# A change to a kernel

A Trainium2 kernel in raw Bass. Each change is traced through the code before it is run; then its result is given, and at the end why.

## The inputs

From the reference program:

~~~python
kernel_name = 'mk_hybrid_d1_jaxref_r8_11f4c0'
~~~

The reference program's inputs, by name, type and shape:

~~~text
L0_attn_a_x: float32 [1, 2048, 128]
L0_attn_a_qkv_w: float32 [384, 128]
L0_attn_a_qkv_b: float32 [384]
L0_attn_a_kn_g: float32 [8]
L0_attn_a_kn_b: float32 [8]
L0_attn_a_vn_g: float32 [8]
L0_attn_a_vn_b: float32 [8]
L0_attn_a_temperature: float32 [16, 1, 1]
L0_attn_a_attn_bias: float32 [16, 8, 8]
L0_attn_a_p1_w: float32 [128, 128]
L0_attn_a_p1_b: float32 [128]
L0_attn_a_p2_w: float32 [128, 128]
L0_attn_a_p2_b: float32 [128]
L0_attn_b_W_w: float32 [3072, 128]
L0_attn_b_W_b: float32 [3072]
L0_attn_b_out_w: float32 [128, 1024]
L0_attn_b_out_b: float32 [128]
L0_ffn_w_gate: int32 [384, 128]
L0_ffn_w_up: int32 [384, 128]
L0_ffn_w_down: int32 [128, 384]
~~~

## The kernel

This version passes the check below. Parts that the changes do not touch are left out, as marked.

~~~python
import math
from contextlib import ExitStack
import concourse.bass as bass
from concourse import mybir
F32 = mybir.dt.float32
F32R = mybir.dt.float32r
F16 = mybir.dt.float16
I32 = mybir.dt.int32
ALU = mybir.AluOpType
ACT = mybir.ActivationFunctionType
AX = mybir.AxisListType.X
P = 128
EPS = 1e-5
BLK = 512
DH = 64
HD = 8
VW = 2 * DH + 1
LAG = 3
RING = 4
P_SCALE = math.log(32.0)
V_LIMIT = 2.0 ** 13
PAIR = 64
HEAD = 32
ROT = 6
MAX_FROM = 5
SIDE = 3
SHIFT_AT = 29
H_RING = 5
LOW_DVE = (2, 29)
def aux_jobs(p, last):
    v, parity = p % HEAD, (p // HEAD + 1) % 2
    jobs = []
    for b in range(4):
        if p % PAIR == (HEAD + 8 * b + 12) % PAIR:
            jobs.append(("turn", b))
        if p % PAIR == (HEAD + 8 * b + 13) % PAIR:
            jobs.append(("out", b))
    if last and p >= HEAD:
        return jobs
    if v < 2:
        jobs += [("proj", parity, 2 * v), ("proj", parity, 2 * v + 1)]
    if MAX_FROM <= v < SHIFT_AT:
        n = sum(SIDE - len(aux_jobs(p - v + u + PAIR, True)) for u in range(MAX_FROM, v))
        jobs = [("max", parity, k) for k in range(n, min(64, n + SIDE - len(jobs)))] + jobs
    if v == SHIFT_AT:
        jobs.append(("shift", parity))
    return jobs
def max_operands(n):
    return (n // 2, n % 2) if n < 16 else (8 + (n - 16) // 2, n % 2) if n < 32 else ((n - 32) // 2, 2 + n % 2)
def low_on_dve(p, last):
    if last and HEAD <= p:
        return p % 3 == 1
    return p % HEAD in LOW_DVE
def block_program(nc, a):
    T = a["xT"].shape[1]
    C = P
    NT, NB = T // P, T // BLK
    H2 = a["wkq"].shape[0]
    NP = H2 // 2
    FH = a["wd"].shape[0] // P
    assert T == 2048 and a["xT"].shape[0] == C and H2 * DH == 1024 and FH == 3
    with ExitStack() as ctx:
        def sb(name, shape, dt=F32):
            return ctx.enter_context(nc.sbuf_tensor(name, shape, dt))
        def sem(name):
            return ctx.enter_context(nc.semaphore(name))
        ps = ctx.enter_context(nc.psum_tensor("ps", [P, 8, BLK], F32))
        s_ps = ps[:, 0:4, :].rearrange("p (r k) n -> p r k n", r=2)
        o_ps = ps[:, 4:6, :]
        def aux_bank(m, first=False):
            return 4 + m % 4 if first else 6 + m % 2
        xT = sb("xT_sb", [P, T])
# ... lines 73 to 80 left out
        k2 = [sb(f"k2_{i}", [P, T], F32R) for i in range(2)]
# ... lines 82 to 98 left out
        o_raw = sb("o_raw", [P, 2, 2, VW])
        o_sb = sb("o_sb", [P, NT, 2 * DH])
        oT = sb("oT", [P, BLK])
        v_unscale = sb("v_unscale", [P, NP])
        y_bias = sb("y_bias", [P, 1])
# ... lines 104 to 106 left out
        v_scale = sb("v_scale", [P, NP])
        room = v_flat[:].bitcast(F32)
        at = [0]
        def carve(n):
            at[0] += n
            assert at[0] <= room.shape[1]
            return room[:, at[0] - n:at[0]]
        kv = carve(NT * 256).rearrange("p (t n) -> p t n", n=256)
        kv_sq = carve(2048).rearrange("p (r n) -> p r n", r=2)
        qT, attT, hT = carve(T), carve(T), carve(T)
        w_a = carve(5 * P)
        rows = carve(4 * HD + 256)
        gb8 = rows[:, 0:4 * HD].rearrange("p (s n) -> p s n", n=HD)
        wkv, wkv_b = w_a[:, 0:256], rows[:, 4 * HD:]
        wq, p1w, p2w = (w_a[:, 256 + i * P:256 + (i + 1) * P] for i in range(3))
        wkv_mean = carve(64)
        mask = carve(P)
        gamma, beta = carve(256), carve(256)
        kv_rstd = carve(4 * 128).rearrange("p (u n) -> p u n", u=4)
        kv_bd, kv_bias = carve(P), carve(P)
        ff_w = carve(3 * FH * P)
        ff_s, ff_h = (room[:, i * BLK:(i + 2) * BLK].rearrange("p (r n) -> p r n", r=2) for i in (0, 2))
        wv = p_hi[:].rearrange("p r n -> p (r n)").bitcast(F32)[:, 0:1024].rearrange("p (j c) -> p j c", c=C)
        wv_sq = p_hi[:].rearrange("p r n -> p (r n)").bitcast(F32)[:, 1024:2048].rearrange("p (j c) -> p j c", c=C)
        ints, w32 = (ff_w.bitcast(t).rearrange("p (j c) -> p j c", c=P) for t in (I32, F32))
        w_hi, w_lo = (w[:, 0:3 * FH * P].rearrange("p (j c) -> p j c", c=P) for w in (k1[0], q1[0]))
        def h_parts(i):
            r = i % H_RING
            if r == 4:
                return k1[0][:, 3 * BLK:], q1[0][:, 3 * BLK:]
            return k2[0][:, r * BLK:(r + 1) * BLK], q2[0][:, r * BLK:(r + 1) * BLK]
        xn_hi, xn_lo = k1[1], q1[1]
        wv_hi, wv_lo = q2[1][:, 0:2 * BLK], q2[1][:, 2 * BLK:4 * BLK]
        woT = o_sb[:].rearrange("p t n -> p (t n)")[:, 1024:2048].rearrange("p (j c) -> p j c", c=C)
        ln_sq = p32[:, :, 0:BLK]
        ln_std = p32[:, 0, BLK:2 * BLK]
        v32 = p32[:].rearrange("p r n -> p (r n)").rearrange("p (s n) -> p s n", n=BLK)
        def f32(ap):
            return ap.bitcast(F32)
# ... lines 146 to 148 left out
        dve_step = sem("dve_step")
        centred, squared, averaged, rooted, inverted, spread_std, normed = (
            sem(n) for n in ("centred", "squared", "averaged", "rooted", "inverted", "spread_std", "normed"))
        kv_done, kv_moved, kv_squared, kv_summed, kv_rooted, kv_scaled, kv_gamma, kv_ready = (
            sem(n) for n in ("kv_done", "kv_moved", "kv_squared", "kv_summed", "kv_rooted", "kv_scaled",
                             "kv_gamma", "kv_ready"))
        zeros_done, eps_ready = sem("zeros_done"), sem("eps_ready")
        gamma_ready, q_done, q_moved, kvprod_done, kv_bd_ready = (
            sem(n) for n in ("gamma_ready", "q_done", "q_moved", "kvprod_done", "kv_bd_ready"))
        att_done, att_moved, p1_done, gelu_done, p2_done, x_new = (
            sem(n) for n in ("att_done", "att_moved", "p1_done", "gelu_done", "p2_done", "x_new"))
        w32_ready, w_hi_ready, w_lo_ready, gu_done, silu_done, h_done, h_hi_done, h_lo_done, down_done = (
            sem(n) for n in ("w32_ready", "w_hi_ready", "w_lo_ready", "gu_done", "silu_done", "h_done", "h_hi_done", "h_lo_done",
                             "down_done"))
        xn_hi_done, xn_lo_done = sem("xn_hi_done"), sem("xn_lo_done")
        v_summed, v_rooted, wv_scaled, wv_turned, wv_ready, v_done, v_moved, v_lo_done, ones_done = (
            sem(n) for n in ("v_summed", "v_rooted", "wv_scaled", "wv_turned", "wv_ready", "v_done",
                             "v_moved", "v_lo_done", "ones_done"))
# ... lines 167 to 179 left out
        AUX_PAIR = sum(len(aux_jobs(p, False)) for p in range(ROT, ROT + PAIR))
        def first_jobs(p):
            return [j for j in aux_jobs(p, False) if j[0] in ("proj", "max", "shift")]
        PROLOGUE = [j for p in range(ROT) for j in first_jobs(p)]
        AUX_FIRST = NB + 4 * NT + 1
        assert AUX_PAIR % 2 == 0
        def aux_before(p, last, first=False):
            if first:
                return AUX_FIRST + sum(len(first_jobs(q)) for q in range(p))
            return AUX_FIRST + len(PROLOGUE) + sum(len(aux_jobs(q, last)) for q in range(ROT, p))
        def low_count(p, last, dve):
            return sum(low_on_dve(q % PAIR, last) == dve for q in range(p + 1))
        LOW_PAIR = {dve: low_count(PAIR - 1, False, dve) for dve in (True, False)}
        block = ctx.enter_context(nc.Block())
        @block.sync
        def _(sp):
            for b in range(NB):
                sp.dma_start(xT[:, b * BLK:(b + 1) * BLK], a["xT"][:, b * BLK:(b + 1) * BLK]).then_inc(x_in[b], 16)
            sp.dma_start(w_a, a["w_a"]).then_inc(a_in, 16)
            sp.dma_start(rows, a["rows"].rearrange("(o n) -> o n", o=1).broadcast_to([P, 4 * HD + 256])
                         ).then_inc(a_in, 16)
            sp.dma_start(mask, a["mask"]).then_inc(a_in, 16)
            def load_ff():
                sp.dma_start(ints[:, 0:2 * FH, :], a["wgu"]).then_inc(ff_in, 16)
                sp.dma_start(ints[:, 2 * FH:3 * FH, :], a["wd"].rearrange("(j p) d -> p j d", p=P)).then_inc(ff_in, 16)
            load_ff()
            def load_w(i, n):
                sp.dma_start(wkq[i][:], a["wkq"][bass.ds(n, 1), :, :].rearrange("o c m -> (o c) m")
                             ).then_inc(w_in[i], 16)
                sp.dma_start(bkq[i][:], a["bkq"][bass.ds(n, 1), :].rearrange("o (m u) -> (o m) u", u=1)
                             ).then_inc(w_in[i], 16)
            def load_v(i, n):
                sp.dma_start(v_head[i][:].rearrange("p t v -> p (t v)"),
                             v_all[:, bass.ds(n, 1), :, :].rearrange("p o t v -> p (o t v)")).then_inc(v_in[i], 16)
            def load_wo(g):
                sp.dma_start(wo[:], a["woT"][bass.ds(g * P, P), :]).then_inc(wo_in, 16)
                sp.dma_start(unscale[:], v_unscale[:, bass.ds(g, 1)]).then_inc(wo_in, 16)
            def spread(i, n, half):
                cols = slice(half * T // 2, (half + 1) * T // 2)
                sp.wait_ge(kq_split, n * 2 + half + 1)
                sp.dma_start(f32(q1[i][0:DH, cols]), f32(k1[i][DH:P, cols])).then_inc(spread_hi, 16)
                sp.dma_start(f32(q1[i][DH:P, cols]), f32(k1[i][DH:P, cols])).then_inc(spread_hi, 16)
                sp.dma_start(f32(k2[i][DH:P, cols]), f32(k1[i][0:DH, cols])).then_inc(spread_hi, 16)
                sp.wait_ge(spread_hi, n * 96 + half * 48 + 48)
                sp.dma_start(f32(k1[i][DH:P, cols]), f32(q2[i][0:DH, cols])).then_inc(spread_lo[half], 16)
            def place_shift(i, n):
                sp.wait_ge(shift_ready, n + 1)
                for half in range(2):
                    sp.wait_ge(spread_lo[half], n * 16 + 16)
                sp.dma_start(f32(q2[i][0:1, :]).rearrange("o (t n) -> o t n", t=NT), f32(shift[:])).then_inc(shift_in, 16)
# ... lines 230 to 234 left out
            sp.wait_ge(v_lo_done, 2 * NT)
            sp.wait_ge(ones_done, 3)
            load_v(0, 0)
            load_v(1, 1)
# ... lines 239 to 265 left out
            for b in range(NB):
                sp.wait_ge(x_new, 2 * NB + b + 1)
                sp.dma_start(a["out"][:, b * BLK:(b + 1) * BLK], xT[:, b * BLK:(b + 1) * BLK]).then_inc(stored, 16)
            sp.wait_ge(stored, 16 * NB)
        @block.tensor
        def _(pe):
            def cols(b):
                return slice(b * BLK, (b + 1) * BLK)
            def layernorm(k, x_ready):
                def average(b):
                    pe.wait_ge(squared, NB * k + b + 1)
                    pe.matmul(ps[32 * b:32 * b + 32, 7, :], mean[:, 0:32], ln_sq[:, b, :], start=True, stop=True
                              ).then_inc(averaged, 1)
                for b in range(NB):
                    pe.wait_ge(*x_ready(b))
                    pe.matmul(ps[:, b, :], centre, xT[:, cols(b)], start=True, stop=True).then_inc(centred, 1)
                    if b:
                        average(b - 1)
                average(NB - 1)
                for _ in range(5):
                    pe.matmul(ps[:, 4, :], centre, xT[:, cols(0)], start=True, stop=True)
                pe.wait_ge(inverted, k + 1)
                for b in range(NB):
                    pe.matmul(ps[:, 4 + b, :], first_row[32 * b:32 * b + 32, :], ln_std[32 * b:32 * b + 32, :],
                              start=True, stop=True).then_inc(spread_std, 1)
            def product(out, a_hi, a_lo, b_hi, b_lo, start=True, stop=True):
                pe.matmul(out, a_hi, b_hi, start=start, stop=False)
                pe.matmul(out, a_lo, b_hi, start=False, stop=False)
                return pe.matmul(out, a_hi, b_lo, start=False, stop=stop)
            def swiglu(f, k):
                n = NB * FH
                def down(b):
                    pe.wait_ge(h_lo_done, n * f + FH * (b + 1))
                    for j in range(FH):
                        w = 2 * FH + j
                        last = product(ps[:, b, :], w_hi[:, w, :], w_lo[:, w, :], *h_parts(FH * b + j),
                                       start=(j == 0), stop=(j == FH - 1))
                    last.then_inc(down_done, 1)
                pe.wait_ge(w_lo_ready, f + 1)
                for i in range(n):
                    b, j = divmod(i, FH)
                    pe.wait_ge(normed, NB * k + (2 if i == 0 else NB))
                    if j == 0:
                        pe.wait_ge(xn_lo_done, NB * (k - 1) + b + 1)
                    if i >= 2:
                        pe.wait_ge(h_done, n * f + i - 1)
                    bank = 4 + 2 * (i % 2)
                    product(ps[:, bank, :], w_hi[:, j, :], w_lo[:, j, :], xn_hi[:, cols(b)], xn_lo[:, cols(b)])
                    product(ps[:, bank + 1, :], w_hi[:, FH + j, :], w_lo[:, FH + j, :], xn_hi[:, cols(b)],
                            xn_lo[:, cols(b)]).then_inc(gu_done, 1)
                    if j == 1 and b:
                        down(b - 1)
                down(NB - 1)
            pe.wait_ge(const_in, 16)
            layernorm(0, lambda b: (x_in[b], 16))
            pe.wait_ge(gamma_ready, 1)
            for u in range(4):
                pe.wait_ge(normed, 2 if u == 0 else NB)
                for t in range(4 * u, 4 * u + 4):
                    last = pe.matmul(ps[:, t // 2, (t % 2) * 256:(t % 2) * 256 + 256], xnT[:, t * P:(t + 1) * P],
                                     wkv, start=True, stop=True, skip_group_check=True)
                last.then_inc(kv_done, 1)
# ... lines 328 to 341 left out
            last.then_inc(kvprod_done, 1)
            pe.wait_ge(kv_bd_ready, 1)
            pe.wait_ge(wv_ready, 1)
            for s in range(NB + 2):
                if s < NB:
                    pe.wait_ge(q_moved, s + 1)
                    pe.matmul(ps[:, s, :], kv_bd, qT[:, cols(s)], start=True, stop=True).then_inc(att_done, 1)
                if 1 <= s <= NB:
                    pe.wait_ge(att_moved, s)
                    pe.matmul(ps[:, 3 + s, :], p1w, attT[:, cols(s - 1)], start=True, stop=True).then_inc(p1_done, 1)
                if s >= 2:
                    pe.wait_ge(gelu_done, s - 1)
                    pe.matmul(ps[:, s - 2, :], p2w, hT[:, cols(s - 2)], start=True, stop=True).then_inc(p2_done, 1)
            layernorm(1, lambda b: (x_new, b + 1))
            swiglu(0, 1)
            layernorm(2, lambda b: (x_new, NB + b + 1))
            def aux(job, bank):
                out = ps[:, bank, :]
                kind, i = job[0], job[1]
                if kind == "proj":
                    return pe.matmul(out, wkq[i][:], xnT[:, cols(job[2])], start=True, stop=True)
                if kind == "max":
                    t, kb = max_operands(job[2])
                    return pe.matmul(out, q1[i][:, t * P:(t + 1) * P], k1[i][:, cols(kb)], start=True, stop=True)
                if kind == "shift":
                    return pe.transpose(out[0:NT, 0:P], neg_max[:], ident)
                if kind == "turn":
                    for t in range(4):
                        last = pe.transpose(out[:, t * P:(t + 1) * P], o_sb[:, 4 * i + t, :], ident)
                    return last
                return pe.matmul(out, wo[:], oT[:], start=True, stop=True)
            def scores(p, kt):
                i, (qb, kp) = p // HEAD % 2, divmod(p % HEAD, 8)
                k = slice((2 * kp + kt) * P, (2 * kp + kt + 1) * P)
                out = s_ps[:, p % 2, kt, :]
                pe.matmul(out, k1[i][:, k], q1[i][:, cols(qb)], start=True, stop=False)
                last = pe.matmul(out, k2[i][:, k], q2[i][:, cols(qb)], start=False, stop=True)
                if kt == 1:
                    last.then_inc(scores_done, 1)
            def times_v(p):
                i, v = p // HEAD % 2, p % HEAD
                for kt in range(2):
                    k = 2 * (v % 8) + kt
                    for t in range(4):
                        at0 = (t % 2) * VW
                        w = slice(kt * BLK + t * P, kt * BLK + (t + 1) * P)
                        pe.matmul(o_ps[:, t // 2, at0:at0 + VW], p_hi[:, p % RING, w], v_head[i][:, k, :],
                                  start=(k == 0 and t % 2 == 0), stop=False, skip_group_check=True)
# ... lines 390 to 392 left out
                last.then_inc(pv_done, 1)
            pe.wait_ge(normed, 3 * NB)
            pe.wait_ge(w_in[0], 32)
            for b in range(NB):
                aux(("proj", 0, b), aux_bank(b, True)).then_inc(aux_done, 1)
            def first_max(n):
                if n == 0:
                    pe.wait_ge(spread_lo[0], 16)
                if n == 16:
                    pe.wait_ge(spread_lo[1], 16)
                pe.wait_ge(aux_used, NB + n - 3)
                aux(("max", 0, n), aux_bank(NB + n, True)).then_inc(aux_done, 1)
            AHEAD, WITH = 6, 3
            for i in range(2 * NT):
# ... lines 407 to 411 left out
                tile, w = slice(t * P, (t + 1) * P), slice(half * BLK, (half + 1) * BLK)
                product(ps[:, i % 4, :], xn_hi[:, tile], xn_lo[:, tile], wv_hi[:, w], wv_lo[:, w]).then_inc(v_done, 1)
                n = WITH * (i - AHEAD)
                for k in range(max(n, 0), min(n + WITH, 4 * NT)):
# ... lines 416 to 419 left out
            def tick(g, p, last, first=False):
# ... lines 421 to 424 left out
                def side(k):
# ... lines 426 to 439 left out
                    after_turn = job[0] == "out" and k == 0 and len(jobs) < 3
                    pe.wait_ge(aux_used, m if after_turn else m - 1)
                    aux(job, aux_bank(done + k)).then_inc(aux_done, 1)
                first_side = len(jobs) - 3
# ... lines 444 to 459 left out
                if with_v:
# ... lines 461 to 464 left out
                    owner = low_on_dve(q % PAIR, last)
                    pe.wait_ge(lo_dve if owner else lo_pool, g * LOW_PAIR[owner] + low_count(q, last, owner))
                    times_v(q)
                assert len(jobs) <= 3
# ... lines 469 to 473 left out
            for p in range(ROT, ROT + PAIR):
                tick(NP - 1, p, True)
            layernorm(3, lambda b: (aux_used, (NP - 1) * AUX_PAIR + aux_before(ROT + PAIR, True)))
            swiglu(1, 3)
        @block.scalar
        def _(act):
            act.dma_start(consts[:], a["consts"]).then_inc(const_in, 16)
            act.dma_start(wv, a["wv"].rearrange("(j p) c -> p j c", p=P)).then_inc(vw_in, 16)
            act.dma_start(columns[:], a["columns"]).then_inc(bias_in, 16)
            act.dma_start(woT, a["woT"].rearrange("(j p) d -> p j d", p=P)).then_inc(bias_in, 16)
            def cols(b):
                return slice(b * BLK, (b + 1) * BLK)
            def load_table(f):
                nc.scalar.activation(idle[:], eps[:], f)
            def layernorm(k):
                if k:
                    load_table(ACT.Sqrt)
                for b in range(NB):
                    act.wait_ge(centred, NB * k + b + 1)
                    nc.scalar.activation(ln_sq[:, b, :], ps[:, b, :], ACT.Square).then_inc(squared, 1)
                act.wait_ge(averaged, NB * k + NB)
                if k == 0:
                    act.wait_ge(eps_ready, 1)
                nc.scalar.activation(ln_std, ps[:, 7, :], ACT.Sqrt, bias=eps[:]).then_inc(rooted, 1)
                for b in range(NB) if k else ():
                    act.wait_ge(normed, NB * k + b + 1)
                    nc.scalar.activation(xn_hi[:, cols(b)], xnT[:, cols(b)], ACT.Copy).then_inc(xn_hi_done, 1)
            def swiglu(f):
                n = NB * FH
                for i in range(n + 1):
                    if i < n:
                        act.wait_ge(gu_done, n * f + i + 1)
                        if i >= 2:
                            act.wait_ge(h_done, n * f + i - 1)
                        nc.scalar.activation(ff_s[:, i % 2, :], ps[:, 4 + 2 * (i % 2), :], ACT.Silu
                                             ).then_inc(silu_done, 1)
                    if i >= 1:
                        act.wait_ge(h_done, n * f + i)
                        if i > H_RING:
                            act.wait_ge(down_done, NB * f + (i - 1 - H_RING) // FH + 1)
                        nc.scalar.activation(h_parts(i - 1)[0], ff_h[:, (i - 1) % 2, :], ACT.Copy
                                             ).then_inc(h_hi_done, 1)
            act.wait_ge(v_summed, 1)
            nc.scalar.activation(v_norm[:], v_norm[:], ACT.Sqrt, scale=float(C)).then_inc(v_rooted, 1)
            layernorm(0)
            for u in range(4):
                act.wait_ge(kv_moved, u + 1)
                if u >= 2:
                    act.wait_ge(kv_summed, u - 1)
                nc.scalar.activation(kv_sq[:, u % 2, :], kv[:, 4 * u:4 * u + 4, :].rearrange("p t n -> p (t n)"),
                                     ACT.Square).then_inc(kv_squared, 1)
                act.wait_ge(q_done, u + 1)
                nc.scalar.activation(qT[:, cols(u)], ps[:, u, :], ACT.Identity, bias=bq).then_inc(q_moved, 1)
                act.wait_ge(kv_summed, u + 1)
                nc.scalar.activation(kv_rstd[:, u, :], kv_rstd[:, u, :], ACT.Sqrt, bias=eps[:], scale=1.0 / HD
                                     ).then_inc(kv_rooted, 1)
            for b in range(NB):
                act.wait_ge(p1_done, b + 1)
                nc.scalar.activation(hT[:, cols(b)], ps[:, 4 + b, :], ACT.Gelu, bias=p1b).then_inc(gelu_done, 1)
            layernorm(1)
            swiglu(0)
            layernorm(2)
            act.wait_ge(normed, 3 * NB)
            for i in range(2 * NT):
                t, half = divmod(i, 2)
                act.wait_ge(v_done, i + 1)
                nc.scalar.activation(v_all[:, half * 8:half * 8 + 8, t, 0:DH],
                                     ps[:, i % 4, :].rearrange("p (h d) -> p h d", d=DH), ACT.Copy)
                if i >= 8:
                    act.wait_ge(v_lo_done, i - 7)
                nc.scalar.activation(v32[:, i % 8, :], ps[:, i % 4, :], ACT.Copy).then_inc(v_moved, 1)
            def tick(g, p, last, first=False):
                c = g * PAIR + p
                q = p - LAG
                if not (last and p >= PAIR):
                    src = s_ps[:, p % 2, :, :].rearrange("p k n -> p (k n)")
                    act.wait_ge(scores_done, c + 1)
                    if not (first and p < RING):
                        r = p - RING
                        owner = low_on_dve(r % PAIR, last)
                        act.wait_ge(lo_dve if owner else lo_pool, g * LOW_PAIR[owner] + low_count(r, last, owner))
                    nc.scalar.activation(p32[:, p % RING, :], src, ACT.Exp, scale=DH ** -0.5).then_inc(exp_done, 1)
                if q >= 0 and q % 8 == 7 and not (last and q >= PAIR):
                    act.wait_ge(pv_done, g * PAIR + q + 1)
                    act.wait_ge(o_used, g * 8 + q // 8 + 1)
                    nc.scalar.activation(o_raw[:], o_ps[:, :, 0:2 * VW].rearrange("p b (t v) -> p b t v", v=VW),
                                         ACT.Copy).then_inc(o_read, 1)
                if not (last and p >= PAIR):
                    if not (first and p < RING):
                        act.wait_ge(pv_done, c - RING + 1)
                    nc.scalar.activation(p_hi[:, p % RING, :], src, ACT.Exp, scale=DH ** -0.5).then_inc(hi_done, 1)
            act.wait_ge(v_lo_done, 2 * NT)
            for p in range(ROT):
                tick(0, p, False, first=True)
# ... lines 568 to 570 left out
            for p in range(ROT, ROT + PAIR):
                tick(NP - 1, p, True)
            layernorm(3)
            swiglu(1)
        @block.vector
        def _(dve):
            steps = {"n": 0, "g": None, "per": 0}
            def step_wait(k):
                steps["n"] += k
                dve.wait_ge(dve_step, steps["n"] if steps["g"] is None else steps["g"] * steps["per"] + steps["n"])
            def link(ins):
                ins.then_inc(dve_step, 1)
                step_wait(1)
            def cols(b):
                return slice(b * BLK, (b + 1) * BLK)
            def layernorm(k):
                for b in range(NB):
                    dve.wait_ge(squared, NB * k + b + 1)
                    nc.vector.tensor_copy(xnT[:, cols(b)], ps[:, b, :]).then_inc(dve_step, 1)
                dve.wait_ge(rooted, k + 1)
                nc.vector.reciprocal(ln_std, ln_std).then_inc(inverted, 1)
                step_wait(NB)
                for b in range(NB):
                    dve.wait_ge(spread_std, NB * k + b + 1)
                    nc.vector.tensor_tensor(xnT[:, cols(b)], ps[:, 4 + b, :], xnT[:, cols(b)], ALU.mult
                                            ).then_inc(normed, 1)
            def swiglu(f):
                n = NB * FH
                def down(b):
                    dve.wait_ge(down_done, NB * f + b + 1)
                    nc.vector.tensor_tensor(xT[:, cols(b)], ps[:, b, :], xT[:, cols(b)], ALU.add
                                            ).then_inc(x_new, 1)
                for i in range(n):
                    b, j = divmod(i, FH)
                    dve.wait_ge(silu_done, n * f + i + 1)
                    if i >= 2:
                        dve.wait_ge(h_lo_done, n * f + i - 1)
                    nc.vector.tensor_tensor(ff_h[:, i % 2, :], ps[:, 5 + 2 * (i % 2), :], ff_s[:, i % 2, :],
                                            ALU.mult).then_inc(h_done, 1)
                    if j == 2 and b:
                        down(b - 1)
                down(NB - 1)
            nc.vector.memset(eps[:], EPS).then_inc(eps_ready, 1)
            dve.wait_ge(vw_in, 16)
            link(nc.vector.tensor_tensor(wv_sq, wv, wv, ALU.mult))
            nc.vector.tensor_reduce(v_norm[:], wv_sq, AX, ALU.add).then_inc(v_summed, 1)
            dve.wait_ge(v_rooted, 1)
            link(nc.vector.tensor_scalar(v_norm[:], v_norm[:], 1e-30, None, ALU.max))
            link(nc.vector.tensor_scalar(v_pow[:].bitcast(I32), v_norm[:].bitcast(I32), 0x7F800000, None,
                                         ALU.bitwise_and))
            nc.vector.tensor_scalar(v_unscale[:], v_pow[:], 1.0 / V_LIMIT, None, ALU.mult)
            link(nc.vector.reciprocal(v_scale[:], v_pow[:]))
            link(nc.vector.tensor_scalar(v_scale[:], v_scale[:], V_LIMIT, None, ALU.mult))
# ... lines 624 to 626 left out
            for w in (wkv, wkv_b):
                w8 = w.rearrange("p (h d) -> p h d", d=HD)
                link(nc.vector.tensor_reduce(wkv_mean[:, 0:32], w8, AX, ALU.add))
                link(nc.vector.scalar_tensor_tensor(w8, wkv_mean[:, 0:32].unsqueeze(2).broadcast_to([P, 32, HD]),
                                                    -1.0 / HD, w8, ALU.mult, ALU.add))
            for s in range(2):
                for dst, i in ((gamma, s), (beta, 2 + s)):
# ... lines 634 to 642 left out
            def kv_move(u):
                dve.wait_ge(kv_done, u + 1)
                nc.vector.tensor_tensor(kv[:, 4 * u:4 * u + 4, :],
                                        ps[:, 2 * u:2 * u + 2, :].rearrange("p b (t n) -> p (b t) n", n=256),
                                        wkv_b.unsqueeze(1).broadcast_to([P, 4, 256]), ALU.add
                                        ).then_inc(kv_moved, 1)
            def groups(u):
                return kv[:, 4 * u:4 * u + 4, :].rearrange("p t (h d) -> p (t h) d", d=HD)
            def kv_sum(u):
                dve.wait_ge(kv_squared, u + 1)
                nc.vector.tensor_reduce(kv_rstd[:, u, :], kv_sq[:, u % 2, :].rearrange("p (g d) -> p g d", d=HD),
                                        AX, ALU.add).then_inc(kv_summed, 1)
            def kv_norm(u):
                dve.wait_ge(kv_rooted, u + 1)
                link(nc.vector.reciprocal(kv_rstd[:, u, :], kv_rstd[:, u, :]))
                nc.vector.tensor_tensor(groups(u), groups(u),
                                        kv_rstd[:, u, :].unsqueeze(2).broadcast_to([P, 128, HD]), ALU.mult
                                        ).then_inc(kv_scaled, 1)
# ... lines 661 to 672 left out
            nc.vector.tensor_tensor(wv_lo, wv_ps, f32(wv_hi), ALU.subtract)
            nc.vector.tensor_scalar(y_bias[:], ps[:, 7, 0:1], out_b[:], None, ALU.add).then_inc(wv_ready, 1)
            dve.wait_ge(kvprod_done, 1)
            link(nc.vector.scalar_tensor_tensor(kv_bd, ps[:, 4, 0:P], temp, mask, ALU.mult, ALU.mult))
            nc.vector.tensor_tensor(kv_bd, kv_bd, kv_bias, ALU.add).then_inc(kv_bd_ready, 1)
            def att_move(b):
                dve.wait_ge(att_done, b + 1)
                nc.vector.tensor_tensor(attT[:, cols(b)], ps[:, b, :], xnT[:, cols(b)], ALU.add).then_inc(att_moved, 1)
            def a_out(b):
                link(nc.vector.tensor_tensor(xT[:, cols(b)], xT[:, cols(b)], xnT[:, cols(b)], ALU.add))
                dve.wait_ge(p2_done, b + 1)
                nc.vector.scalar_tensor_tensor(xT[:, cols(b)], ps[:, b, :], p2b, xT[:, cols(b)], ALU.add, ALU.add
                                               ).then_inc(x_new, 1)
            for b in range(NB):
                att_move(b)
# ... lines 688 to 691 left out
            layernorm(2)
            def take(job, bank, m, n):
                dve.wait_ge(aux_done, m + 1)
                src = ps[:, bank, :]
                kind, i = job[0], job[1]
                if kind == "proj":
                    b = job[2]
                    link(nc.vector.tensor_scalar(k1[i][:, cols(b)], src, bkq[i][:], None, ALU.add))
                    if b % 2:
                        nc.vector.scalar_tensor_tensor(q2[i][:, cols(b)], src, bkq[i][:], f32(k1[i][:, cols(b)]),
                                                       ALU.add, ALU.subtract).then_inc(aux_used, 1)
                        dve.wait_ge(aux_used, m + 1)
                        dve.sem_inc(kq_split)
                    else:
                        nc.vector.scalar_tensor_tensor(q2[i][:, cols(b)], src, bkq[i][:], f32(k1[i][:, cols(b)]),
                                                       ALU.add, ALU.subtract).then_inc(aux_used, 1)
                elif kind == "max":
                    t, kb = max_operands(job[2])
                    ins = nc.vector.tensor_reduce(maxes[:, t, kb:kb + 1], src, AX, ALU.max).then_inc(aux_used, 1)
                    if job[2] == 4 * NT - 1:
                        dve.wait_ge(aux_used, m + 1)
                        link(nc.vector.tensor_reduce(row_max[:], maxes[:], AX, ALU.max))
                        nc.vector.tensor_scalar(neg_max[:], row_max[:], -1.0, P_SCALE * DH ** 0.5, ALU.mult, ALU.add
                                                ).then_inc(neg_max_ready, 1)
                elif kind == "shift":
                    if not (isinstance(n, int) and n < 0):
                        dve.wait_ge(shift_in, n * 16 + 16)
                    nc.vector.tensor_copy(shift[:], src[0:NT, 0:P]).then_inc(aux_used, 1)
                    dve.wait_ge(aux_used, m + 1)
                    dve.sem_inc(shift_ready)
                elif kind == "turn":
                    nc.vector.tensor_scalar(oT[:], src, unscale[:], None, ALU.mult).then_inc(aux_used, 1)
                else:
                    nc.vector.tensor_tensor(xT[:, cols(job[1])], src, xT[:, cols(job[1])], ALU.add
                                            ).then_inc(aux_used, 1)
            dve.wait_ge(w_in[0], 32)
            for b in range(NB):
                take(("proj", 0, b), aux_bank(b, True), b, -1)
            for i in range(2):
                nc.vector.memset(k2[i][0:DH, :].bitcast(F32), 0.0).then_inc(zeros_done, 1)
            for i in range(2):
                dve.wait_ge(zeros_done, i + 1)
                nc.vector.memset(k2[i][0:1, :].bitcast(F32), 1.0).then_inc(ones_done, 1)
            link(nc.vector.tensor_scalar(xT[:], xT[:], y_bias[:], None, ALU.add))
            for n in range(4 * NT):
                take(("max", 0, n), aux_bank(NB + n, True), NB + n, -1)
            take(("shift", 0), aux_bank(NB + 4 * NT, True), NB + 4 * NT, -1)
            def low(g, p, last):
                c = g * PAIR + p
                dve.wait_ge(hi_done, c + 1)
                if not (isinstance(c, int) and c < RING):
                    dve.wait_ge(pv_done, c - RING + 1)
                nc.vector.tensor_tensor(p_lo[:, p % RING, :], p32[:, p % RING, :], p_hi[:, p % RING, :], ALU.subtract
                                        ).then_inc(lo_dve, 1)
            dve.sem_inc(o_used)
            def o_sum(g, q):
                dve.wait_ge(o_read, g * 8 + q // 8 + 1)
                nc.vector.reciprocal(rden[:].unsqueeze(3), o_raw[:, :, :, DH:DH + 1]).then_inc(dve_step, 1)
                nc.vector.tensor_tensor(o_raw[:, :, :, 0:DH], o_raw[:, :, :, 0:DH], o_raw[:, :, :, DH + 1:VW], ALU.add
                                        ).then_inc(dve_step, 1)
                steps["n"] += 2
            def o_divide(q):
                qb, i = q // 8 % 4, q // HEAD % 2
                dst = o_sb[:, 4 * qb:4 * qb + 4, i * DH:(i + 1) * DH].rearrange("p (b t) d -> p b t d", b=2)
                step_wait(0)
                nc.vector.tensor_tensor(dst, o_raw[:, :, :, 0:DH], rden[:].unsqueeze(3).broadcast_to([P, 2, 2, DH]),
                                        ALU.mult).then_inc(o_used, 1)
            def tick(g, p, last, first=False):
                jobs = first_jobs(p) if first else aux_jobs(p, last)
                done = aux_before(p, last, first)
                q = p - LAG - 1
                ends = q >= 0 and q % 8 == 7 and not (last and q >= PAIR)
                for k in range(3):
                    if k < len(jobs):
                        m = done + k if first else g * AUX_PAIR + done + k
                        take(jobs[k], aux_bank(done + k), m, g * 2 + p // HEAD)
                    if k == 0 and ends:
# ... lines 769 to 773 left out
            for p in range(ROT):
                tick(0, p, False, first=True)
            steps["per"] = 8 + 2 * 8 + 2
            with dve.Fori(0, NP - 1) as g:
                steps["g"], before = g, steps["n"]
                for p in range(ROT, ROT + PAIR):
                    tick(g, p, False)
                assert steps["n"] - before == steps["per"], steps["n"] - before
            steps["g"], steps["n"] = None, before + (NP - 1) * steps["per"]
            for p in range(ROT, ROT + PAIR):
                tick(NP - 1, p, True)
            layernorm(3)
            swiglu(1)
        @block.gpsimd
        def _(pool):
            def w_parts(f):
                pool.wait_ge(ff_in, 32 * (f + 1))
                nc.gpsimd.tensor_scalar(w32, ints, 1.0 / 127.0, None, ALU.mult).then_inc(w32_ready, 1)
                pool.wait_ge(w32_ready, f + 1)
                nc.gpsimd.tensor_copy(w_hi, w32).then_inc(w_hi_ready, 1)
                pool.wait_ge(w_hi_ready, f + 1)
                nc.gpsimd.tensor_tensor(w_lo, w32, f32(w_hi), ALU.subtract).then_inc(w_lo_ready, 1)
            w_parts(0)
            for u in range(4):
                kv_u = kv[:, 4 * u:4 * u + 4, :]
                pool.wait_ge(kv_scaled, u + 1)
                nc.gpsimd.tensor_tensor(kv_u, kv_u, gamma.unsqueeze(1).broadcast_to([P, 4, 256]), ALU.mult
                                        ).then_inc(kv_gamma, 1)
                pool.wait_ge(kv_gamma, u + 1)
                nc.gpsimd.tensor_tensor(kv_u, kv_u, beta.unsqueeze(1).broadcast_to([P, 4, 256]), ALU.add
                                        ).then_inc(kv_ready, 1)
            def xn_low(k):
                for b in range(NB):
                    c = slice(b * BLK, (b + 1) * BLK)
                    pool.wait_ge(xn_hi_done, NB * (k - 1) + b + 1)
                    nc.gpsimd.tensor_tensor(xn_lo[:, c], xnT[:, c], f32(xn_hi[:, c]), ALU.subtract
                                            ).then_inc(xn_lo_done, 1)
            def swiglu(f):
                for i in range(NB * FH):
                    pool.wait_ge(h_hi_done, NB * FH * f + i + 1)
                    hi, lo = h_parts(i)
                    nc.gpsimd.tensor_tensor(lo, ff_h[:, i % 2, :], f32(hi), ALU.subtract).then_inc(h_lo_done, 1)
            xn_low(1)
            swiglu(0)
            xn_low(2)
            pool.wait_ge(x_new, 2 * NB)
            nc.gpsimd.memset(v_all[:, :, :, DH:DH + 1], 1.0).then_inc(ones_done, 1)
            for i in range(2 * NT):
                t, half = divmod(i, 2)
                heads = slice(half * 8, half * 8 + 8)
                pool.wait_ge(v_moved, i + 1)
                nc.gpsimd.tensor_tensor(v_all[:, heads, t, DH + 1:VW],
                                        v32[:, i % 8, :].rearrange("p (h d) -> p h d", d=DH),
                                        v_all[:, heads, t, 0:DH], ALU.subtract).then_inc(v_lo_done, 1)
            def tick(g, p, last, first=False):
                if low_on_dve(p % PAIR, last):
                    return
                c = g * PAIR + p
                pool.wait_ge(hi_done, c + 1)
                if not (first and p < RING):
                    pool.wait_ge(pv_done, c - RING + 1)
                nc.gpsimd.tensor_tensor(p_lo[:, p % RING, :], p32[:, p % RING, :], p_hi[:, p % RING, :], ALU.subtract
                                        ).then_inc(lo_pool, 1)
            for p in range(ROT):
                tick(0, p, False, first=True)
            with pool.Fori(0, NP - 1) as g:
                for p in range(ROT, ROT + PAIR):
                    tick(g, p, False)
            for p in range(ROT, PAIR):
                tick(NP - 1, p, True)
            w_parts(1)
            xn_low(3)
            swiglu(1)
def kernel(**inputs):
# ... lines 848 to 853 left out
    D = H2 * DH
# ... lines 855 to 877 left out
    for name, v in arrays.items():
        v = np.ascontiguousarray(v)
        maps[f"in_{name}"] = v
        args[name] = nc.dram_tensor(f"in_{name}", v.shape, mybir.dt.from_np(v.dtype), kind="ExternalInput").ap()
    args["out"] = nc.dram_tensor("out_xT", (C, T), F32, kind="ExternalOutput").ap()
# ... lines 883 to 886 left out
~~~

## The check

Each version is built for the chip and then run in the instruction-level simulator with its race detector on. The run must end, and the outputs must be finite and agree with the reference within bounds. A version can fail by a data race, a semaphore race, a deadlock, NaN or inf, wrong values, a read of memory that it has not written, or a refusal by the build. The simulator fills memory that was never written with NaN and refuses most reads of bytes that still belong to an earlier tile. The race detector takes semaphore waits and drains, with what follows from them, as order. Queue order serves between TensorE's matmuls and transposes, except in the row-tile case below; on another engine it does not order a compute instruction's write after an earlier compute instruction's read, whatever the distance. It also counts as data races, when nothing orders them, two engines on one PSUM bank and 32-partition quadrant, reads included; two matmuls from different row tiles of one tiling mode into one bank and quadrant; and two Pool instructions in which different Q7 cores both read or both write the same 16 partitions, the cores being counted from each operand's start partition. A wait on an engine's compute instruction covers its earlier compute instructions. Most reads of SBUF or PSUM bytes last written under another tensor's name are refused, padding included.

## Change 1, to the kernel above

~~~diff
--- before.py
+++ after.py
@@ -125,7 +125,7 @@
         kv_rstd = carve(4 * 128).rearrange("p (u n) -> p u n", u=4)
         kv_bd, kv_bias = carve(P), carve(P)
         ff_w = carve(3 * FH * P)
-        ff_s, ff_h = (room[:, i * BLK:(i + 2) * BLK].rearrange("p (r n) -> p r n", r=2) for i in (0, 2))
+        ff_s, ff_h = (room[:, i * BLK:(i + 3) * BLK].rearrange("p (r n) -> p r n", r=3) for i in (0, 3))
         wv = p_hi[:].rearrange("p r n -> p (r n)").bitcast(F32)[:, 0:1024].rearrange("p (j c) -> p j c", c=C)
         wv_sq = p_hi[:].rearrange("p r n -> p (r n)").bitcast(F32)[:, 1024:2048].rearrange("p (j c) -> p j c", c=C)
         ints, w32 = (ff_w.bitcast(t).rearrange("p (j c) -> p j c", c=P) for t in (I32, F32))
@@ -295,21 +295,24 @@
             def swiglu(f, k):
                 n = NB * FH
                 def down(b):
-                    pe.wait_ge(h_lo_done, n * f + FH * (b + 1))
+                    if b >= 2:
+                        pe.wait_ge(x_new, NB * (f + 1) + b - 1)
                     for j in range(FH):
+                        pe.wait_ge(h_lo_done, n * f + FH * b + j + 1)
                         w = 2 * FH + j
-                        last = product(ps[:, b, :], w_hi[:, w, :], w_lo[:, w, :], *h_parts(FH * b + j),
+                        last = product(ps[:, b % 2, :], w_hi[:, w, :], w_lo[:, w, :], *h_parts(FH * b + j),
                                        start=(j == 0), stop=(j == FH - 1))
                     last.then_inc(down_done, 1)
                 pe.wait_ge(w_lo_ready, f + 1)
                 for i in range(n):
                     b, j = divmod(i, FH)
-                    pe.wait_ge(normed, NB * k + (2 if i == 0 else NB))
                     if j == 0:
                         pe.wait_ge(xn_lo_done, NB * (k - 1) + b + 1)
-                    if i >= 2:
-                        pe.wait_ge(h_done, n * f + i - 1)
-                    bank = 4 + 2 * (i % 2)
+                    if i in (1, 2):
+                        pe.wait_ge(normed, NB * k + 2 * i)
+                    if i >= 3:
+                        pe.wait_ge(h_done, n * f + i - 2)
+                    bank = 2 + 2 * (i % 3)
                     product(ps[:, bank, :], w_hi[:, j, :], w_lo[:, j, :], xn_hi[:, cols(b)], xn_lo[:, cols(b)])
                     product(ps[:, bank + 1, :], w_hi[:, FH + j, :], w_lo[:, FH + j, :], xn_hi[:, cols(b)],
                             xn_lo[:, cols(b)]).then_inc(gu_done, 1)
@@ -503,15 +506,15 @@
                 for i in range(n + 1):
                     if i < n:
                         act.wait_ge(gu_done, n * f + i + 1)
-                        if i >= 2:
-                            act.wait_ge(h_done, n * f + i - 1)
-                        nc.scalar.activation(ff_s[:, i % 2, :], ps[:, 4 + 2 * (i % 2), :], ACT.Silu
+                        if i >= 3:
+                            act.wait_ge(h_done, n * f + i - 2)
+                        nc.scalar.activation(ff_s[:, i % 3, :], ps[:, 2 + 2 * (i % 3), :], ACT.Silu
                                              ).then_inc(silu_done, 1)
                     if i >= 1:
                         act.wait_ge(h_done, n * f + i)
                         if i > H_RING:
                             act.wait_ge(down_done, NB * f + (i - 1 - H_RING) // FH + 1)
-                        nc.scalar.activation(h_parts(i - 1)[0], ff_h[:, (i - 1) % 2, :], ACT.Copy
+                        nc.scalar.activation(h_parts(i - 1)[0], ff_h[:, (i - 1) % 3, :], ACT.Copy
                                              ).then_inc(h_hi_done, 1)
             act.wait_ge(v_summed, 1)
             nc.scalar.activation(v_norm[:], v_norm[:], ACT.Sqrt, scale=float(C)).then_inc(v_rooted, 1)
@@ -598,14 +601,14 @@
                 n = NB * FH
                 def down(b):
                     dve.wait_ge(down_done, NB * f + b + 1)
-                    nc.vector.tensor_tensor(xT[:, cols(b)], ps[:, b, :], xT[:, cols(b)], ALU.add
+                    nc.vector.tensor_tensor(xT[:, cols(b)], ps[:, b % 2, :], xT[:, cols(b)], ALU.add
                                             ).then_inc(x_new, 1)
                 for i in range(n):
                     b, j = divmod(i, FH)
                     dve.wait_ge(silu_done, n * f + i + 1)
-                    if i >= 2:
-                        dve.wait_ge(h_lo_done, n * f + i - 1)
-                    nc.vector.tensor_tensor(ff_h[:, i % 2, :], ps[:, 5 + 2 * (i % 2), :], ff_s[:, i % 2, :],
+                    if i >= 3:
+                        dve.wait_ge(h_lo_done, n * f + i - 2)
+                    nc.vector.tensor_tensor(ff_h[:, i % 3, :], ps[:, 3 + 2 * (i % 3), :], ff_s[:, i % 3, :],
                                             ALU.mult).then_inc(h_done, 1)
                     if j == 2 and b:
                         down(b - 1)
@@ -727,11 +730,6 @@
             dve.wait_ge(w_in[0], 32)
             for b in range(NB):
                 take(("proj", 0, b), aux_bank(b, True), b, -1)
-            for i in range(2):
-                nc.vector.memset(k2[i][0:DH, :].bitcast(F32), 0.0).then_inc(zeros_done, 1)
-            for i in range(2):
-                dve.wait_ge(zeros_done, i + 1)
-                nc.vector.memset(k2[i][0:1, :].bitcast(F32), 1.0).then_inc(ones_done, 1)
             link(nc.vector.tensor_scalar(xT[:], xT[:], y_bias[:], None, ALU.add))
             for n in range(4 * NT):
                 take(("max", 0, n), aux_bank(NB + n, True), NB + n, -1)
@@ -786,6 +784,11 @@
             swiglu(1)
         @block.gpsimd
         def _(pool):
+            def ones_row(i):
+                nc.gpsimd.memset(k2[i][0:DH, :].bitcast(F32), 0.0).then_inc(zeros_done, 1)
+                pool.wait_ge(zeros_done, 2 - i)
+                nc.gpsimd.memset(k2[i][0:1, :].bitcast(F32), 1.0).then_inc(ones_done, 1)
+            ones_row(1)
             def w_parts(f):
                 pool.wait_ge(ff_in, 32 * (f + 1))
                 nc.gpsimd.tensor_scalar(w32, ints, 1.0 / 127.0, None, ALU.mult).then_inc(w32_ready, 1)
@@ -812,10 +815,11 @@
                 for i in range(NB * FH):
                     pool.wait_ge(h_hi_done, NB * FH * f + i + 1)
                     hi, lo = h_parts(i)
-                    nc.gpsimd.tensor_tensor(lo, ff_h[:, i % 2, :], f32(hi), ALU.subtract).then_inc(h_lo_done, 1)
+                    nc.gpsimd.tensor_tensor(lo, ff_h[:, i % 3, :], f32(hi), ALU.subtract).then_inc(h_lo_done, 1)
             xn_low(1)
             swiglu(0)
             xn_low(2)
+            ones_row(0)
             pool.wait_ge(x_new, 2 * NB)
             nc.gpsimd.memset(v_all[:, :, :, DH:DH + 1], 1.0).then_inc(ones_done, 1)
             for i in range(2 * NT):
~~~

### Trace

1. Hunks in order.
 - `ff_s, ff_h`: three slots each, `room` columns 0-1535 and 1536-3071, instead of two each.
 - PE `swiglu`: `down(b)` moves from bank b to bank `b % 2`, waits on `x_new` for b >= 2, and waits on `h_lo_done` per j. The gate/up pairs move to banks `2 + 2 * (i % 3)`. The `normed` and `h_done` waits change.
 - ACT `swiglu`: modulus 3, banks 2, 4, 6, `h_done` threshold i - 2.
 - DVE `swiglu`: modulus 3, banks 3, 5, 7, `h_lo_done` threshold i - 2, and `down` reads `b % 2`.
 - DVE: the memsets of `k2[i]` with `zeros_done` and `ones_done` are removed.
 - Pool: `ones_row(1)` is added at the start and `ones_row(0)` after `xn_low(2)`. The `ff_h` read uses modulus 3.

2. Does the larger `ff_s`/`ff_h` reach live data? `kv = carve(NT * 256)` takes columns 0-4095 of `room`, so 3072 columns stay inside `kv`. `kv` is last read by the products counted in `kvprod_done`. `kv_bd_ready`, then att, `x_new` and `layernorm(1)` follow that before any silu. `ff_w` lies above 4096. No overlap with live data.

3. Does the first gate/up pair (i=0, banks 2 and 3) collide with the layernorm? Its `normed` wait is gone, but `pe.wait_ge(xn_lo_done, NB * (k - 1) + b + 1)` remains. That Pool instruction waited for `xn_hi_done`, whose ACT copy waited for `normed` NB*k+1. The DVE multiply behind `normed` follows the four `tensor_copy` reads of banks 0-3 and their `step_wait(NB)`. The ACT squares of banks 0-3 precede the ACT copy. Ordered.

4. i=1 uses banks 4 and 5 and waits `normed` NB*k+2, which covers the DVE reads of `ps[:, 4]` and `ps[:, 5]`. i=2 uses banks 6 and 7 and waits NB*k+4. The spread matmuls on other row tiles were complete before those DVE reads, so crossing row tiles is covered as well.

5. Middle trip i=3 (f=0): banks 2 and 3 again, with `h_done` >= 1. That is the DVE multiply for i=0, which read bank 3 and had waited for silu 0 reading bank 2. Last trip i=11: banks 6 and 7, last used at i=8, `h_done` >= 9. This is exact.

6. SBUF slots: silu i=3 writes `ff_s` slot 0 after `h_done` >= 1. DVE i=3 writes `ff_h` slot 0 after `h_lo_done` >= 1, and that Pool subtract waited for the ACT copy of the same slot. Both readers are covered.

7. Can the new waits lock? PE `down(2)` runs at i=10 and waits `x_new` >= 5, which DVE `down(0)` gives after its i=5 once `down_done` >= 1 (PE i=4). `down(3)` waits `x_new` >= 6, from DVE `down(1)` after i=8 with `down_done` >= 2 (PE i=7). ACT copy of h 11 waits `down_done` >= 3, from PE i=10. No cycle appears.

8. Within `swiglu`, bank 0 carries `down(0)` then `down(2)`, and bank 1 carries `down(1)` then `down(3)`. For f=0 the `x_new` counts are 5, 6, 7, 8 for b = 0..3, since att gave 1..4. `down(2)` overwrites bank 0 after 5, `down(3)` overwrites bank 1 after 6. Inside the loop the reuse is ordered.

9. Who writes banks 0 and 1 next? After `swiglu(0, 1)`, PE runs `layernorm(2, lambda b: (x_new, NB + b + 1))`. Its loop does `pe.wait_ge(*x_ready(b))` and then `pe.matmul(ps[:, b, :], centre, ...)`. For b=0 the wait is `x_new` >= 5 and for b=1 it is `x_new` >= 6. Formerly bank b was read by DVE `down(b)`, whose increment is exactly that count. Now bank 0 is last read by DVE `down(2)` (count 7) and bank 1 by DVE `down(3)` (count 8).

10. Does another wait close this? PE's last waits before it are those of `down(3)`: `x_new` >= 6 and `h_lo_done` >= 12. The latter leads through Pool and ACT to DVE's i=11 multiply, `h_done` 12. In DVE program order the i=11 multiply comes first, then `down(2)` under `j == 2 and b`, then `down(3)`. So neither final read is covered. In `layernorm(2)`, `average(0)` waits `squared` only after both b=0 and b=1 matmuls have been issued.

11. In time: PE finishes `down(3)`, raises `down_done` to 4, and goes on. Both `x_new` waits are already met, as `down(3)` itself needed 6. The centre matmul into bank 0 starts, and then the one into bank 1. DVE `down(3)` must first see `down_done` 4 and then read 512 columns of bank 1. Nothing makes the bank 1 write wait for that read. The Trainium skill's PSUM page says two engines on one bank and quadrant at once give an error and that the hardware does not arbitrate. The write could also replace the sums of block 3. This is an unordered write against a read, on every schedule.

12. Remaining places. The end of `swiglu(1, 3)` has no later PE writer. `layernorm(1)` before `swiglu(0)` is covered by step 3.

13. `ones_row(1)`: `zeros_done` 1 then the row memset. `ones_row(0)` waits 2. The third `ones_done` comes from the `v_all` memset, so `sp.wait_ge(ones_done, 3)` still balances. `k2[1]` has no printed alias at the start; its declaration's neighbours are left out. `k2[0]` held `h_parts`. `xn_low(2)` waits on `xn_hi_done`, which follows `layernorm(2)` matmuls queued behind every `down`, so PE reads are past. The removed DVE block carried only `zeros_done` waits for its own memsets. A memset in SBUF is an operation the GPSIMD engine has.

14. Forecast: one fault stands, the centre matmuls of `layernorm(2)` into banks 0 and 1 against the DVE reads for `down(2)` and `down(3)`. It lacks any ordering, so the race detector should report it before wrong values in the output are compared.

Verdict before the run: it fails with a data race (chance of passing: 3 in 100).

### Result

The version failed with a data race.

~~~text
PsumBankConflict: PSUM bank conflict (core 0): PE WRITE(ps) and the earlier DVE READ(ps) both use PSUM bank 0, partitions 0-31, and nothing orders them: the earlier instruction is DVE instruction #85 and engine PE is only synchronized with DVE instructions through #84.
Prior Instruction I-6472 : DVE TensorTensor wait:S[down_done]>=3 out=[dt.float32@xT_sb_set+1024:[[2048, 128], [1, 512]]] in=[dt.float32@ps_set:[[4096, 128], [1, 512]], dt.float32@xT_sb_set+1024:[[2048, 128], [1, 512]]] op=AluOpType.add  update:S[x_new]++1
Current Instruction I-556 :  PE Matmult wait:S[x_new]>=5 out=[dt.float32@ps_set:[[4096, 128], [1, 512]]] in=[dt.float32@xT_sb_set:[[2048, 128], [1, 512]], dt.float32@consts_set+128:[[512, 128], [1, 128]]] start_tensor_calc=True stop_tensor_calc=True tile_size=(128, 128) tile_position=(0, 0)  update:S[centred]++1
~~~

## Trying a fix

Step 10 found this. DVE instruction #85 is `down(2)`, whose read of PSUM bank 0 brings `x_new` to 7, while I-556 waits for 5. PE's knowledge ends at #84, the i=11 multiply. Centre matmul 0 needs 7, and matmul 1 needs 8.

~~~diff
--- before.py
+++ after.py
@@ -358,5 +358,5 @@
             layernorm(1, lambda b: (x_new, b + 1))
             swiglu(0, 1)
-            layernorm(2, lambda b: (x_new, NB + b + 1))
+            layernorm(2, lambda b: (x_new, NB + min(b + 3, NB)))
             def aux(job, bank):
                 out = ps[:, bank, :]
~~~

The waits become 7, 8, 8, 8, so both last bank reads precede the centre matmuls, and each still covers its `xT` block. DVE reaches `x_new` 8 without anything from `layernorm(2)`, so no lock arises. `layernorm(3)` starts from `aux_used` and needs no change. The remaining risk is a second fault in the moved Pool memsets: `k2[1]` may have an unprinted alias, and the order before the first scores likely comes through `v_lo_done` and `v_moved`. Chance of passing: 88 in 100.

The patched version passed the check.

The run confirms that waits of 7 and 8 remove the reported race and that no other finding followed; the patched version was not run on a chip. The patch cures the fault. The try's words that both last bank reads precede the centre matmuls hold bank by bank: matmul 0 comes after the add of `down(2)` but may still overlap that of `down(3)`, while matmuls 1 to 3 come after both. The 8 before matmuls 2 and 3 adds nothing beyond queue order. The forecast guessed at left-out lines for a `k2[1]` alias and the scores' order.

## Why change 1 failed

The rule is the check's: two engines on one PSUM bank and quadrant must be ordered. The Trainium skill's PSUM page gives it for the chip too: an overlap raises `PSUM_COLLISION`, and colliding readers mostly get wrong data. Before the change block b used bank b, so `NB + b + 1` was exactly the count of its reader. A chip would be exposed whenever the accesses overlap.

The trace in hindsight. The verdict before the run was right. Steps 8 to 10 decided it and hold: they set the count that releases each bank beside the count that `layernorm(2)` waits for, and show where the `h_lo_done` chain stops. Step 2 rested on left-out lines for its claim that `kv` is last read by the products behind `kvprod_done`, and step 13 left the declarations beside `k2[1]` open. The failing run settles only the bank 0 pair; bank 1 rests on the code. The patched version's pass supports the closings on the three-slot ring, the `normed` waits and the moved memsets, as the patch leaves those lines alone. It also supports step 7's finding of no lock, since both `x_new` waits inside `down` remain.

To carry over. When blocks of an accumulation are folded onto fewer PSUM banks, recompute for every bank the count raised by its last reader, and check that the waits ahead of the next phase's first write to that bank, with what follows from them, reach that count. Checking only the reuse inside the changed loop is not enough.
